# A change to a kernel

A Trainium2 kernel in raw Bass. Each change is traced through the code before it is run; then its result is given, and at the end why.

## The inputs

From the reference program:

~~~python
kernel_name = 'mk_flamingo_gated_d2_seqx_r4_0ba456'
~~~

The reference program's inputs, by name, type and shape:

~~~text
x: float32 [4, 512, 512]
ctx_512: float32 [4, 512, 128]
g_xattn: float32 [2]
g_ffn: float32 [2]
L0_xattn_Wq: float32 [128, 128]
L0_xattn_Wk: float32 [128, 128]
L0_xattn_gamma_raw: float32 []
L0_ffn_w_gate: float32 [2048, 512]
L0_ffn_w_up: float32 [2048, 512]
L0_ffn_w_down: float32 [512, 2048]
L1_xattn_Wc: float32 [512, 512]
L1_xattn_bc: float32 [512]
L1_ffn_gate_kernel: float32 [512, 8]
L1_ffn_w0_kernel: float32 [8, 512, 1024]
L1_ffn_w1_kernel: float32 [8, 512, 1024]
L1_ffn_wo_kernel: float32 [8, 1024, 512]
~~~

## The kernel

This version passes the check below. Parts that the changes do not touch are left out, as marked.

~~~python
from contextlib import ExitStack
import concourse.bass as bass
from concourse import mybir
P = 128
NB, S, D = 4, 512, 512
DC = 128
TPB = S // P
NT = NB * TPB
I = 2048
BLK = 32
TOPK = int(S * 0.3)
# ... lines 12 to 18 stand in the diff
CH = 1024
WSCALE = 64.0
# ... lines 21 to 26 left out
SIM_SCALE = 1.0 / (float(DC // 4) ** 0.5 * 4)
# ... lines 28 to 32 left out
F32, BF16, F16 = mybir.dt.float32, mybir.dt.bfloat16, mybir.dt.float16
F8, I32, U32 = mybir.dt.float8e4, mybir.dt.int32, mybir.dt.uint32
AX = mybir.AxisListType.X
def beyond(step, n):
    return not isinstance(step, int) or step > n
def bass_flamingo(nc, x, ctx_512, g_xattn, g_ffn, Wq, Wk, gamma_raw, w_gate, w_up, w_down,
                  Wc, bc, gate_kernel, w0, w1, wo, out):
    with ExitStack() as stack:
        def sb(name, shape, dt):
            return stack.enter_context(nc.sbuf_tensor(name, shape, dt))
        def sem(name):
            return stack.enter_context(nc.semaphore(name))
        PS = stack.enter_context(nc.psum_tensor("PS", [P, 8 * 512], F32))
        bank = [PS[:, i * 512:(i + 1) * 512] for i in range(8)]
        X = sb("X", [P, NT * D], F32)
# ... lines 48 to 50 left out
        ident_h = sb("ident_h", [P, P], F16)
        par = sb("par", [P, 8], F32)
        tg = sb("tg", [P, 8], F32)
        coef = sb("coef", [P, 4], F32)
        stats = sb("stats", [P, NT * 6], F32)
        lnt = sb("lnt", [P, 5, NT], F32)
        vare = sb("vare", [P, NT], F32)
# ... lines 58 to 65 stand in the diff
        id0 = sem("id0"); id_ready = sem("id_ready"); coef_ready = sem("coef_ready")
        ln_stats = sem("ln_stats"); ln_pow = sem("ln_pow"); ln_ready = sem("ln_ready")
# ... lines 68 to 70 left out
        wt_ps = sem("wt_ps"); wt_sb = sem("wt_sb")
        ht_ps = sem("ht_ps"); ht_sb = sem("ht_sb"); qk_ps = sem("qk_ps"); qk_sb = sem("qk_sb")
        sim_ps = sem("sim_ps"); sim_sb = sem("sim_sb"); sig_sb = sem("sig_sb")
        a_ready = sem("a_ready")
        at_ps = sem("at_ps"); x1_done = sem("x1_done"); lin = sem("lin")
        stored = sem("stored")
        HT, QT, KT = ([R3[:, 1024 * k + 512 * n:1024 * k + 512 * n + 512] for n in range(2)] for k in range(3))
        WQK = R3[:, 5120:5376]
        WT = R3[:, 5376:5632]
        s1 = R3[:, 5632:5648]
        s2 = R3[:, 5648:5664]
# ... lines 82 to 156 left out
        rm_done = sem("rm_done")
        st_ps = sem("st_ps"); exp_done = sem("exp_done"); pv_ps = sem("pv_ps"); sx_done = sem("sx_done"); sx_step = sem("sx_step")
# ... lines 159 to 170 stand in the diff
        LG = R2[:, 2560:2688]
# ... lines 172 to 187 stand in the diff
        wraw_in = [sem(f"wraw_in{k}") for k in range(RING)]
        cut_hi = sem("cut_hi"); cut_lo = sem("cut_lo"); gk_in = sem("gk_in")
        dz_ready = sem("dz_ready"); dhi = sem("dhi"); dlo = sem("dlo"); dzt_ps = sem("dzt_ps")
        dzt_sb = sem("dzt_sb")
        lg_ps = sem("lg_ps"); lg_sb = sem("lg_sb"); rstep = sem("rstep"); gap = sem("gap")
        gap_exp = sem("gap_exp")
# ... lines 194 to 206 stand in the diff
                engine.sem_inc(s, 1)
        def sp_load(sp):
            sp.dma_start(C[:, :].rearrange("p (b t d) -> p b t d", b=NB, t=TPB),
# ... lines 210 to 212 left out
            sp.dma_start(par[:, 0:2], g_xattn.partition_broadcast(P)).then_inc(par_in, 16)
            sp.dma_start(par[:, 2:4], g_ffn.partition_broadcast(P)).then_inc(par_in, 16)
            sp.dma_start(par[:, 4:5], gamma_raw.partition_broadcast(P)).then_inc(par_in, 16)
# ... lines 216 to 218 left out
        def pool_consts(pool):
# ... lines 220 to 222 left out
            nc.gpsimd.affine_select(out=ident[:], in_=ident[:], compare_op=ALU.not_equal, fill=1.0, base=0,
                                    pattern=[[-1, P]], channel_multiplier=1).then_inc(id0, 1)
            pool.wait_ge(id0, 3)
            nc.gpsimd.tensor_copy(ident_b[:], ident[:]).then_inc(id_ready, 1)
            nc.gpsimd.tensor_copy(ident_h[:], ident[:]).then_inc(id_ready, 1)
        def dve_moments(v, t):
            nc.vector.bn_stats(stats[:, bass.ds(t * 6, 6)], X[:, bass.ds(t * D, D)]).then_inc(ln_stats, 1)
        def ln_tiles(part):
            return slice(NT - 1, NT) if part else slice(0, NT - 1)
        def dve_ln_var(v, n, part):
            half, c, at = stats[:, :].rearrange("p (t k) -> p k t", k=6), ln_tiles(part), (2 * n + part) * 6
# ... lines 234 to 253 left out
        def pe_a(pe):
# ... lines 255 to 259 left out
            def turn(b):
                if b > 1:
                    pe.wait_ge(ht_sb, b - 1)
                for t in range(TPB):
                    mm = nc.tensor.transpose(bank[b % 2][:, t * P:(t + 1) * P],
                                             C[:, (b * TPB + t) * DC:(b * TPB + t + 1) * DC], ident[:])
                mm.then_inc(ht_ps, 1)
# ... lines 267 to 305 left out
        def act_a(act):
# ... lines 307 to 321 left out
            def similarity(b):
                for tile in range(b * TPB, (b + 1) * TPB):
                    act.wait_ge(sim_ps, tile + 1)
                    nc.scalar.activation(SIM[:, tile * S:(tile + 1) * S], bank[4 + tile % TPB], ACT.Copy,
                                         scale=SIM_SCALE).then_inc(sim_sb, 1)
# ... lines 327 to 353 left out
        def pe_search(pe):
            pe.wait_ge(id_ready, 2)
            pe.wait_ge(sim_sb, NT)
            for h in range(HALVES + 2):
                def fold(tiles, weight):
                    lo, hi = tiles
# ... lines 360 to 690 left out
            def body(i, first=False, last=False):
                chain(i, 0, i * 18 + 12)
                v.wait_ge(ib_ready, i * 2 + 1)
                if not first:
                    finish(i - 1)
                chain(i, 1, i * 18 + 18)
                v.wait_ge(ib_ready, i * 2 + 2)
                if not last:
                    prep(i + 2, i * 18 + 24)
                    v.wait_ge(zb_ready, i + 3)
# ... lines 701 to 734 left out
            def turn(i, half):
                h = 2 * i + half
                pe.wait_ge(ib_ready, h + 1)
                if beyond(h, 0):
                    pe.wait_ge(it_sb, h)
                for c in range(8):
                    mm = nc.tensor.transpose(bank[4].bitcast(BF16)[:, c * P:(c + 1) * P],
                                             bib[:, c * P:(c + 1) * P], ident_b[:])
                mm.then_inc(it_ps, 1)
            def down(i, half):
                pe.wait_ge(it_sb, 2 * i + half + 1)
                if half == 0 and beyond(i, 0):
                    pe.wait_ge(x2_done, i)
                for c in range(8):
                    k = half * 8 + c
                    mm = nc.tensor.matmul(bank[5], bit2[:, c * P:(c + 1) * P], WDT[:, k * D:(k + 1) * D],
                                          start=(k == 0), stop=(k == 15))
                mm.then_inc(down_ps if half else down_half, 1)
# ... lines 753 to 785 left out
            def zcopy(i, b):
                act.wait_ge(zt_ps, i + 1)
                if beyond(i, 1):
                    act.wait_ge(gu_ps, 8 * i - 8)
                nc.scalar.copy(bzt[b], bank[6].bitcast(BF16)[:, 0:512]).then_inc(zt_sb, 1)
# ... lines 791 to 805 left out
            def body(i, b, last=False):
                if not last:
                    norm(i + 2)
                silu(i, 1)
                icopy(i, 0)
                zcopy(i + 1, 1 - b)
                silu(i + 1, 0)
                icopy(i, 1)
# ... lines 814 to 857 left out
            def low(i):
                v.wait_ge(qhi, i + 1)
                v.wait_ge(cz_ready, i + 1)
                nc.vector.tensor_tensor(twins(qs, 1), doubled(cz), twins(qs, 0), ALU.subtract).then_inc(qlo, 1)
# ... lines 862 to 957 left out
        def act_c(act):
            def high(i):
                act.wait_ge(qlo, i)
                act.wait_ge(qt_ps, i * 2)
                xt = X[:, i * D:(i + 1) * D]
                nc.scalar.activation(twins(qs, 0), doubled(xt), ACT.Identity, bias=nmr[:, i:i + 1],
                                     scale=rstd[:, i:i + 1]).then_inc(qhi, 1)
                nc.scalar.activation(cz, xt, ACT.Identity, bias=nmr[:, i:i + 1],
                                     scale=rstd[:, i:i + 1]).then_inc(cz_ready, 1)
# ... lines 967 to 1024 left out
        def pe_c(pe):
# ... lines 1026 to 1031 left out
            def scores(n):
# ... lines 1033 to 1036 left out
                at = i // TPB * 2048 + h // 4 * 512
# ... lines 1038 to 1042 left out
            def scores_t(k):
# ... lines 1044 to 1048 left out
                at = i // TPB * 2048 + g * 512 + c * P
# ... lines 1050 to 1052 left out
            def values(k):
# ... lines 1054 to 1057 left out
                at = (i // TPB * TPB + c) * DC + g * HD
# ... lines 1059 to 1104 left out
            for i in range(NT):
                for s in range(NH):
# ... lines 1107 to 1121 left out
                    if s == 4 and i:
                        if i + 2 < NT:
                            pe.wait_ge(qt_sb, 2 * i + 6)
                        elif i > 1:
                            pe.wait_ge(wc_used, i - 1)
# ... lines 1127 to 1145 left out
            pe.wait_ge(wc_used, NT - 1)
            sums(NT - 1)
            sums_turn(NT - 1)
            spread_turn(NT - 1)
# ... lines 1150 to 1169 stand in the diff
            pool.wait_ge(const_step, 2)
            nc.gpsimd.affine_select(out=upper[:], in_=upper[:], compare_op=ALU.is_gt, fill=0.0, base=0,
                                    pattern=[[1, P]], channel_multiplier=-1).then_inc(const_step, 1)
            nc.gpsimd.iota(iot[:, 0:128], pattern=[[0, NT], [1, NE]], base=0, channel_multiplier=0).then_inc(const_step, 1)
            pool.wait_ge(const_step, 4)
        def pool_route_tables(pool):
            pool.wait_ge(dhi, NT)
# ... lines 1177 to 1189 stand in the diff
            def prep(i, b):
                if beyond(i, 1):
                    v.wait_ge(dzt_ps, i - 1)
                    v.wait_ge(dlo, i - 1)
                    v.wait_ge(dhi, i - 1)
                nc.vector.tensor_scalar(dz[b], X[:, bass.ds(i * D, D)], rstd[:, bass.ds(i, 1)], nmr[:, bass.ds(i, 1)],
                                        ALU.mult, ALU.add).then_inc(dz_ready, 1)
# ... lines 1197 to 1203 stand in the diff
                nc.vector.tensor_copy(LG[:, bass.ds(i * NE, NE)], bank[2 + b][:, 0:NE]).then_inc(lg_sb, 1)
            prep(0, 0)
# ... lines 1206 to 1219 left out
            def after(ins):
                step[0] += 1
                ins.then_inc(rstep, 1)
                v.wait_ge(rstep, step[0])
            e_of, far_e, eq, pen, oh1, oh2, l2 = rt(0), rt(4), rt(5), rt(6), rt(7), rt(8), rt(9)
            m1, m2, i1 = rt(10, 16), rt(10)[:, 16:32], rt(10)[:, 32:48]
# ... lines 1226 to 1234 stand in the diff
                after(nc.vector.tensor_tensor(te(eq), te(src), over_e(m), ALU.is_equal))
                after(nc.vector.scalar_tensor_tensor(out=pen, in0=eq, scalar=-100.0, in1=far_e, op0=ALU.mult, op1=ALU.add))
                after(nc.vector.tensor_reduce(i1, te(pen), AX, ALU.min))
# ... lines 1238 to 1241 left out
            nc.vector.tensor_tensor(dgap, m2, m1, ALU.subtract).then_inc(gap, 1)
# ... lines 1243 to 1251 left out
            for k in (1, 2, 4, 8):
                after(nc.vector.tensor_copy(other[:, 0:k * NE], cur[:, 0:k * NE]))
# ... lines 1254 to 1263 stand in the diff
                after(nc.vector.tensor_tensor(o[:, k:NE], a[:, k:NE], a[:, 0:NE - k], ALU.add))
                a, o = o, (cs2 if o is cs else cs)
            after(nc.vector.tensor_tensor(pos, cur, tot, ALU.subtract))
# ... lines 1267 to 1270 left out
            for k, oh in enumerate((oh1, oh2)):
                after(nc.vector.tensor_tensor(pick, pos, oh, ALU.mult))
# ... lines 1273 to 1290 stand in the diff
                    act.wait_ge(lg_ps, i)
                nc.scalar.copy(dzt[b], bank[b]).then_inc(dzt_sb, 1)
# ... lines 1293 to 1301 left out
            nc.scalar.activation(rt(10)[:, 64:80], rt(10)[:, 48:64], ACT.Exp).then_inc(gap_exp, 1)
        def pe_route(pe):
            pe.wait_ge(gk_in, 16)
            def turn(i, b):
                pe.wait_ge(dz_ready, i + 1)
                if beyond(i, 1):
                    pe.wait_ge(dzt_sb, i - 1)
                for k in range(4):
                    mm = nc.tensor.transpose(bank[b][:, k * P:(k + 1) * P], dz[b][:, k * P:(k + 1) * P], ident[:])
                mm.then_inc(dzt_ps, 1)
            def logits(i, b):
# ... lines 1313 to 1318 left out
                mm.then_inc(lg_ps, 1)
# ... lines 1320 to 1328 left out
            nc.tensor.matmul(bank[2][:, 0:P], upper[:], rt(11), start=True, stop=True).then_inc(count_ps, 1)
            nc.tensor.matmul(bank[3][:, 0:P], ones[:], rt(11), start=True, stop=True).then_inc(count_ps, 1)
# ... lines 1331 to 1592 stand in the diff
            pool_linear(pool)
            pool_b_weights(pool)
            pool_ln(pool, 1)
            pool_ln(pool, 2)
            pool_sums(pool)
# ... lines 1598 to 1604 stand in the diff
            act_a(act)
# ... lines 1606 to 1621 left out
        def _(v):
            count_from_one(v, lg_sb)
            dve_a(v)
# ... lines 1625 to 1632 stand in the diff
def kernel(**inputs):
# ... lines 1634 to 1649 left out
~~~

## The check

Each version is built for the chip and then run in the instruction-level simulator with its race detector on. The run must end, and the outputs must be finite and agree with the reference within bounds. A version can fail by a data race, a semaphore race, a deadlock, NaN or inf, wrong values, a read of memory that it has not written, or a refusal by the build. The simulator fills memory that was never written with NaN and refuses most reads of bytes that still belong to an earlier tile. The race detector takes semaphore waits and drains, with what follows from them, as order. Queue order serves between TensorE's matmuls and transposes, except in the row-tile case below; on another engine it does not order a compute instruction's write after an earlier compute instruction's read, whatever the distance. It also counts as data races, when nothing orders them, two engines on one PSUM bank and 32-partition quadrant, reads included; two matmuls from different row tiles of one tiling mode into one bank and quadrant; and two Pool instructions in which different Q7 cores both read or both write the same 16 partitions, the cores being counted from each operand's start partition. A wait on an engine's compute instruction covers its earlier compute instructions. Most reads of SBUF or PSUM bytes last written under another tensor's name are refused, padding included.

## Change 1, to the kernel above

~~~diff
--- before.py
+++ after.py
@@ -12,7 +12,8 @@
 NH, HD = 16, 32
 NG = 4
 NE, MLP = 8, 1024
-SLOT = 256
+SLOT = 128
+ROW = 2 * D + 4
 NSLOT = (2 * NT * P - NE) // SLOT + NE
 RING = 6
 NCH = 12
@@ -58,8 +59,9 @@
         mhalf = sb("mhalf", [P, NT], F32)
         rstd = sb("rstd", [P, NT], F32)
         nmr = sb("nmr", [P, NT], F32)
-        R1 = sb("R1", [P, 16384], F32)
-        R2 = sb("R2", [P, 12288], F32)
+        R12 = sb("R12", [P, 28672], F32)
+        R1 = R12[:, 0:16384]
+        R2 = R12[:, 16384:28672]
         R3 = sb("R3", [P, 8192], F32)
         wring = sb("wring", [P, 4 * CH], F32)
         x_in = sem("x_in"); c_in = sem("c_in"); w_in = sem("w_in"); par_in = sem("par_in")
@@ -159,12 +161,13 @@
         sum_ps = sem("sum_ps"); rs_done = sem("rs_done"); onorm = sem("onorm")
         wc_ps = sem("wc_ps"); wc_used = sem("wc_used"); cot_hi = sem("cot_hi"); cot_lo = sem("cot_lo")
         smo_sb = sem("smo_sb"); smt_ps = sem("smt_ps"); rsp_sb = sem("rsp_sb"); rst_ps = sem("rst_ps"); rcp_sb = sem("rcp_sb")
-        XS = nc.dram_tensor("slot_rows", [NSLOT * SLOT, 2 * D], F16)
-        YS = nc.dram_tensor("slot_out", [NSLOT * SLOT, D], F32)
-        zeros = R2[:, 8192:8192 + D].bitcast(F16)
+        XS = nc.dram_tensor("slot_rows", [NSLOT * SLOT, ROW // 2], I32)
+        zeros = R2[:, 8192:8192 + ROW // 2]
+        ACC = nc.dram_tensor("token_sums", [NT * P + P, D], F32)
         upper = sb("upper", [P, P], F32)
         ones = sb("ones", [P, P], F32)
-        ZHL = R1[:, 0:8192].bitcast(F16)
+        ZHL = R1[:, 0:NT * ROW // 2].bitcast(F16)
+        tags = R1[:, 0:NT * ROW // 2].rearrange("p (t n) -> p n t", t=NT)[:, D:D + 2]
         GK = R2[:, 0:32]
         dz = [R2[:, 512 + 512 * n:1024 + 512 * n] for n in range(2)]
         dzt = [R2[:, 1536 + 512 * n:2048 + 512 * n] for n in range(2)]
@@ -172,16 +175,25 @@
         rt = lambda n, w=128: R2[:, 3072 + 128 * n:3072 + 128 * n + w]
         wts = sb("wts", [P, 2, NT], F32)
         posi = sb("posi", [P, 2 * NT], I32)
-        slot_expert = sb("slot_expert", [P, 24], I32)
         iot = sb("iot", [P, 24 * 8], I32)
-        WSL = [R2[:, 0:12288].bitcast(F16), R1[:, 0:12288].bitcast(F16)]
-        ZT = [R1[:, 12288 + 1024 * n:13312 + 1024 * n].bitcast(F16) for n in range(2)]
-        zin = [R1[:, 14336 + 1024 * n:15360 + 1024 * n].bitcast(F16) for n in range(2)]
-        IH = R3[:, 0:1024].bitcast(F16)
-        IL = R3[:, 1024:2048].bitcast(F16)
-        SL = [R3[:, 2048 + 512 * n:2560 + 512 * n] for n in range(2)]
-        IT = [R3[:, 3072 + 512 * n:3584 + 512 * n] for n in range(2)]
-        ysb = [R3[:, 4096 + 1024 * n:5120 + 1024 * n] for n in range(2)]
+        WBIG = R12[:, :].bitcast(F16)
+        EVEN, ODD = 32768, 0
+        ZT = [R1[:, 12288 + 512 * n:12800 + 512 * n].bitcast(F16) for n in range(2)]
+        zin = [R1[:, 13312 + 516 * n:13312 + 516 * n + ROW // 2] for n in range(2)]
+        SIDX = R1[:, 14400:14440].bitcast(I32)
+        SWT = R1[:, 14440:14480]
+        slot_f = R1[:, 14520:14560]
+        slot_expert = R1[:, 14560:14600].bitcast(I32)
+        slot_place = R1[:, 14600:14640].bitcast(I32)
+        slots_upto = R1[:, 14640:14648].bitcast(I32)
+        turns = R1[:, 14648:14656]
+        SL = [R3[:, 512 * n:512 + 512 * n] for n in range(2)]
+        U = [R3[:, 1024 + 512 * n:1536 + 512 * n] for n in range(2)]
+        IT = [R3[:, 2048 + 512 * n:2560 + 512 * n] for n in range(2)]
+        IH = [R3[:, 3072 + 256 * n:3328 + 256 * n].bitcast(F16) for n in range(2)]
+        IL = [R3[:, 3584 + 256 * n:3840 + 256 * n].bitcast(F16) for n in range(2)]
+        ITT = [R3[:, 4096 + 512 * n:4608 + 512 * n].bitcast(F16) for n in range(2)]
+        ysb = [R3[:, 5120 + 512 * n:5632 + 512 * n] for n in range(2)]
         raw = ([wring[:, k * CH:(k + 1) * CH] for k in range(4)]
                + [R3[:, 6144 + k * CH:6144 + (k + 1) * CH] for k in range(2)])
         zero_set = sem("zero_set"); xs_zero = sem("xs_zero"); const_step = sem("const_step")
@@ -194,13 +206,11 @@
         count_ps = sem("count_ps"); placed = sem("placed"); routed = sem("routed")
         scattered = sem("scattered")
         zin_in = [sem(f"zin_in{n}") for n in range(2)]
-        slz_ps = sem("slz_ps"); slz_act = sem("slz_act"); slz_dve = sem("slz_dve"); h_ps = sem("h_ps")
-        sl_sb = sem("sl_sb"); it32 = sem("it32"); ih_sb = sem("ih_sb"); il_sb = sem("il_sb")
-        y_ps = sem("y_ps")
-        d_ps = sem("d_ps")
-        y_act = sem("y_act"); y_dve = sem("y_dve"); y_out = [sem(f"y_out{n}") for n in range(2)]
-        gathered = [sem(f"gathered{t}") for t in range(NT // 2)]
-        half_added = sem("half_added"); x4_done = sem("x4_done")
+        slz_ps = sem("slz_ps"); slz_act = sem("slz_act"); h_ps = sem("h_ps")
+        sl_sb = sem("sl_sb"); u_sb = sem("u_sb"); it32 = sem("it32"); ih_sb = sem("ih_sb"); il_sb = sem("il_sb")
+        it_turned = sem("it_turned"); itt_sb = sem("itt_sb"); d_ps = sem("d_ps")
+        tagged = sem("tagged"); y_sb = sem("y_sb")
+        x3_out = sem("x3_out"); added = sem("added")
         block = stack.enter_context(nc.Block())
         def count_from_one(engine, *sems):
             for s in sems:
@@ -1150,20 +1160,14 @@
             pe.wait_ge(rcp_sb, NT)
             project(NT - 1)
         def sp_zero(sp):
-            sp.wait_ge(zero_set, 1)
-            sp.dma_start(XS[:, :].rearrange("(p r) n -> p r n", p=P),
-                         zeros.unsqueeze(1).broadcast_to([P, NSLOT * SLOT // P, 2 * D])).then_inc(xs_zero, 16)
-        def chunk_place(w, c):
-            at = (c % 4) * 6 * CH + (c // 4) * 2 * CH
-            return w[:, at:at + CH], w[:, at + CH:at + 2 * CH]
-        def act_cut(act, s, n, c):
-            act.wait_ge(wraw_in[c % RING], s * 32 + (c // RING) * 16 + 16)
-            nc.scalar.activation(chunk_place(WSL[n], c)[0], raw[c % RING], ACT.Copy, scale=WSCALE).then_inc(cut_hi, 1)
-        def dve_cut(v, s, n, c):
-            hi, lo = chunk_place(WSL[n], c)
-            v.wait_ge(cut_hi, s * NCH + c + 1)
-            nc.vector.scalar_tensor_tensor(out=lo, in0=raw[c % RING], scalar=WSCALE, in1=hi, op0=ALU.mult,
-                                           op1=ALU.subtract).then_inc(cut_lo, 1)
+            sp.wait_ge(zero_set, 3)
+            sp.dma_start(XS[:, :].rearrange("(r p) n -> p r n", p=P),
+                         zeros.bitcast(I32).unsqueeze(1).broadcast_to([P, NSLOT * SLOT // P, ROW // 2])).then_inc(xs_zero, 16)
+        def chunk_place(e, c):
+            at = (ODD if e % 2 else EVEN) + (c % 4) * 6 * CH + (c // 4) * 2 * CH
+            return WBIG[:, at:at + CH], WBIG[:, at + CH:at + 2 * CH]
+        def chunk_landed(engine, e, c):
+            engine.wait_ge(wraw_in[c % RING], (e * NCH + c) // RING * 16 + 16)
         def pool_d_consts(pool):
             nc.gpsimd.memset(ones[:], 1.0).then_inc(const_step, 1)
             nc.gpsimd.memset(upper[:], 1.0).then_inc(const_step, 1)
@@ -1177,13 +1181,17 @@
             pool.wait_ge(lg_sb, 2)
             nc.gpsimd.tensor_copy(rt(0), iot[:, 0:128]).then_inc(const_step, 1)
             pool.wait_ge(const_step, 5)
-            nc.gpsimd.iota(iot[:, 0:64], pattern=[[0, NE], [SLOT, 8]], base=0, channel_multiplier=0).then_inc(const_step, 1)
+            nc.gpsimd.iota(iot[:, 0:128], pattern=[[0, NE], [SLOT, 16]], base=0, channel_multiplier=0).then_inc(const_step, 1)
             pool.wait_ge(const_step, 6)
-            nc.gpsimd.tensor_copy(rt(1, 64), iot[:, 0:64]).then_inc(const_step, 1)
-            pool.wait_ge(const_step, 7)
-            nc.gpsimd.iota(iot[:, 0:192], pattern=[[1, 24], [0, NE]], base=0, channel_multiplier=0).then_inc(const_step, 1)
+            nc.gpsimd.tensor_copy(rt(1), iot[:, 0:128]).then_inc(const_step, 1)
+            nc.gpsimd.iota(rt(29, 320).bitcast(I32), pattern=[[1, 40], [0, NE]], base=0, channel_multiplier=0).then_inc(const_step, 1)
             pool.wait_ge(const_step, 8)
-            nc.gpsimd.tensor_copy(rt(2, 192), iot[:, 0:192]).then_inc(const_step, 1)
+            nc.gpsimd.tensor_copy(rt(26, 320), rt(29, 320).bitcast(I32)).then_inc(const_step, 1)
+            nc.gpsimd.iota(iot[:, 128:144], pattern=[[P, NT]], base=0, channel_multiplier=1).then_inc(const_step, 1)
+            nc.gpsimd.memset(turns, 1.0).then_inc(const_step, 1)
+            pool.wait_ge(const_step, 11)
+            nc.gpsimd.memset(turns.rearrange("p (a b) -> p a b", b=2)[:, :, 1], -1.0).then_inc(const_step, 1)
+            nc.gpsimd.tensor_copy(tags[:, 0], iot[:, 128:144]).then_inc(const_step, 1)
         def dve_route(v):
             dve_ln_scale(v, 3)
             v.wait_ge(ln_ready, 4)
@@ -1197,7 +1205,7 @@
             def low(i, b):
                 v.wait_ge(dhi, i + 1)
                 v.wait_ge(dz_ready, i + 1)
-                nc.vector.tensor_tensor(ZHL[:, bass.ds(i * 1024 + 512, 512)], dz[b], ZHL[:, bass.ds(i * 1024, 512)],
+                nc.vector.tensor_tensor(ZHL[:, bass.ds(i * ROW + 512, 512)], dz[b], ZHL[:, bass.ds(i * ROW, 512)],
                                         ALU.subtract).then_inc(dlo, 1)
             def logits(i, b):
                 v.wait_ge(lg_ps, i + 2)
@@ -1226,9 +1234,9 @@
             dgap, egap, den = rt(10)[:, 48:64], rt(10)[:, 64:80], rt(10)[:, 80:96]
             both, pre, tot, inc, inc2 = rt(11), rt(12), rt(13), rt(14), rt(15)
             cmp, ns, cs, cs2, pos, pick, posf = rt(16), rt(18, 8), rt(18)[:, 8:16], rt(18)[:, 16:24], rt(19), rt(20), rt(21, 32)
-            cmp3, ef = rt(22, 192), rt(24, 24)
+            cmp3, par = rt(22, 320), rt(25, 40)
             v.wait_ge(lg_sb, NT + 1)
-            v.wait_ge(const_step, 9)
+            v.wait_ge(const_step, 13)
             after(nc.vector.tensor_scalar(far_e, e_of, 100.0, None, ALU.add))
             for src, m, oh in ((LG, m1, oh1), (l2, m2, oh2)):
                 after(nc.vector.tensor_reduce(m, te(src), AX, ALU.max))
@@ -1254,10 +1262,11 @@
                 after(nc.vector.tensor_tensor(other[:, k * NE:], cur[:, k * NE:], cur[:, 0:P - k * NE], ALU.add))
                 cur, other = other, (inc2 if other is inc else inc)
             total = cur[:, (NT - 1) * NE:]
-            c3 = cmp[:, 0:64].rearrange("p (e j) -> p e j", j=8)
-            after(nc.vector.tensor_tensor(c3, total.unsqueeze(2).broadcast_to([P, NE, 8]),
-                                          rt(1, 64).rearrange("p (e j) -> p e j", j=8), ALU.is_gt))
+            c3 = cmp.rearrange("p (e j) -> p e j", j=16)
+            after(nc.vector.tensor_tensor(c3, total.unsqueeze(2).broadcast_to([P, NE, 16]),
+                                          rt(1).rearrange("p (e j) -> p e j", j=16), ALU.is_gt))
             after(nc.vector.tensor_reduce(ns, c3, AX, ALU.add))
+            after(nc.vector.tensor_scalar(ns, ns, 1.0, None, ALU.max))
             a, o = ns, cs
             for k in (1, 2, 4):
                 after(nc.vector.tensor_copy(o[:, 0:k], a[:, 0:k]))
@@ -1273,18 +1282,22 @@
                 after(nc.vector.tensor_reduce(posf[:, k * NT:(k + 1) * NT], te(pick), AX, ALU.add))
             nc.vector.tensor_copy(posi[:], posf).then_inc(placed, 1)
             s3 = cmp3.rearrange("p (s e) -> p s e", e=NE)
-            after(nc.vector.tensor_tensor(s3, a.unsqueeze(1).broadcast_to([P, 24, NE]),
-                                          rt(2, 192).rearrange("p (s e) -> p s e", e=NE), ALU.is_le))
-            after(nc.vector.tensor_reduce(ef, s3, AX, ALU.add))
-            after(nc.vector.tensor_scalar(ef, ef, float(NE - 1), None, ALU.min))
-            nc.vector.tensor_copy(slot_expert[:], ef).then_inc(routed, 1)
+            after(nc.vector.tensor_tensor(s3, a.unsqueeze(1).broadcast_to([P, 40, NE]),
+                                          rt(26, 320).rearrange("p (s e) -> p s e", e=NE), ALU.is_le))
+            after(nc.vector.tensor_reduce(slot_f, s3[:, :, 0:NE - 1], AX, ALU.add))
+            after(nc.vector.tensor_tensor(s3, s3, turns.unsqueeze(1).broadcast_to([P, 40, NE]), ALU.mult))
+            after(nc.vector.tensor_reduce(par, s3[:, :, 0:NE - 1], AX, ALU.add))
+            after(nc.vector.tensor_scalar(par, par, float(ODD - EVEN), float(EVEN), ALU.mult, ALU.add))
+            after(nc.vector.tensor_copy(slot_place, par))
+            after(nc.vector.tensor_copy(slots_upto, a))
+            nc.vector.tensor_copy(slot_expert, slot_f).then_inc(routed, 1)
         def act_route(act):
             act.wait_ge(wct_ps, 4)
             act.dma_start(GK.rearrange("p (k e) -> p k e", e=NE),
                           gate_kernel.rearrange("(k p) e -> p k e", p=P)).then_inc(gk_in, 16)
             def high(i, b):
                 act.wait_ge(dz_ready, i + 1)
-                nc.scalar.copy(ZHL[:, bass.ds(i * 1024, 512)], dz[b]).then_inc(dhi, 1)
+                nc.scalar.copy(ZHL[:, bass.ds(i * ROW, 512)], dz[b]).then_inc(dhi, 1)
             def zcopy(i, b):
                 act.wait_ge(dzt_ps, i + 1)
                 if beyond(i, 1):
@@ -1331,262 +1344,266 @@
         def pool_scatter(pool):
             pool.wait_ge(placed, 1)
             pool.wait_ge(xs_zero, 16)
-            for t in range(NT):
-                for k in range(2):
+            for k in range(2):
+                if k:
+                    pool.wait_ge(scattered, NT * 16)
+                nc.gpsimd.tensor_copy(tags[:, 1], wts[:, k, :]).then_inc(tagged, 1)
+                pool.wait_ge(tagged, k + 1)
+                for t in range(NT):
                     c = k * NT + t
                     nc.gpsimd.indirect_dma_start(
                         out=XS[:, :], out_offset=bass.IndirectOffsetOnAxis(ap=posi[:, c:c + 1], axis=0),
-                        in_=ZHL[:, t * 1024:(t + 1) * 1024], in_offset=None).then_inc(scattered, 16)
-        def sp_slots(sp):
-            w0_c = w0.rearrange("e (k p) m -> (e k) p m", p=P)
-            w1_c = w1.rearrange("e (k p) m -> (e k) p m", p=P)
-            wo_c = wo.rearrange("e (k c p) m -> (e k) p c m", p=P, c=2)
-            def expert_of(s):
-                return sp.value_load(slot_expert[0:1, bass.ds(s, 1)], min_val=0, max_val=NE - 1)
-            def load(e, s, c):
-                if beyond(s, 0) or c >= RING:
-                    sp.wait_ge(cut_lo, s * NCH + c - RING + 1)
-                r = c % RING
-                if c < 8:
-                    sp.dma_start(raw[r], (w0_c if c < 4 else w1_c)[bass.ds(e * 4 + c % 4, 1)].rearrange(
-                        "a p m -> p (a m)")).then_inc(wraw_in[r], 16)
-                else:
-                    sp.dma_start(raw[r].rearrange("p (c m) -> p c m", c=2),
-                                 wo_c[bass.ds(e * 4 + c % 4, 1)].rearrange("a p c m -> p (a c) m")).then_inc(wraw_in[r], 16)
-            def rows(s, n):
-                sp.dma_start(zin[n].rearrange("p (t n) -> p t n", t=2),
-                             XS[bass.ds(s * SLOT, SLOT), :].rearrange("(t p) n -> p t n", p=P)).then_inc(zin_in[n], 16)
-            def store(s, n):
-                sp.wait_ge(y_act, s + 1)
-                sp.wait_ge(y_dve, s + 1)
-                sp.dma_start(YS[bass.ds(s * SLOT, SLOT), :].rearrange("(t p) n -> p t n", p=P),
-                             ysb[n].rearrange("p (t n) -> p t n", t=2)).then_inc(y_out[n], 16)
-            sp.wait_ge(routed, 1)
-            e = expert_of(0)
-            for c in range(NCH):
-                load(e, 0, c)
-            sp.wait_ge(scattered, 2 * NT * 16)
-            rows(0, 0)
-            rows(1, 1)
-            e = expert_of(1)
-            for c in range(NCH):
-                load(e, 1, c)
-            def turn(s, n):
-                e = expert_of(s)
-                for c in range(6):
-                    load(e, s, c)
-                store(s - 2, n)
-                sp.wait_ge(slz_ps, s - 1)
-                rows(s, n)
-                for c in range(6, NCH):
-                    load(e, s, c)
-            with sp.Fori(2, NSLOT - 1, 2) as s:
-                turn(s, 0)
-                turn(s + 1, 1)
-            turn(NSLOT - 1, 0)
-            store(NSLOT - 2, 1)
-            store(NSLOT - 1, 0)
+                        in_=ZHL[:, t * ROW:(t + 1) * ROW].bitcast(I32), in_offset=None).then_inc(scattered, 16)
+        def sp_x3(sp):
+            sp.wait_ge(wc_used, NT)
+            for b in range(NB):
+                sp.dma_start(ACC[b * S:(b + 1) * S, :].rearrange("(t p) d -> p t d", p=P),
+                             X[:, b * TPB * D:(b + 1) * TPB * D].rearrange("p (t d) -> p t d", t=TPB)).then_inc(x3_out, 16)
+        def sp_experts(sp):
+            sp.wait_ge(lg_ps, 2)
+            for e in range(NE):
+                for c in range(NCH):
+                    n = e * NCH + c
+                    if n >= RING:
+                        sp.wait_ge(cut_lo, n - RING + 1)
+                    r = c % RING
+                    if c < 8:
+                        sp.dma_start(raw[r], (w0 if c < 4 else w1)[e, (c % 4) * P:(c % 4 + 1) * P, :]).then_inc(wraw_in[r], 16)
+                    else:
+                        sp.dma_start(raw[r].rearrange("p (c m) -> p c m", c=2),
+                                     wo[e, (c % 4) * 2 * P:(c % 4 + 1) * 2 * P, :].rearrange(
+                                         "(c p) m -> p c m", p=P)).then_inc(wraw_in[r], 16)
+        PARTS = ((0, 0), (0, 1), (1, 0))
         def pe_slots(pe):
+            def weights(place, at):
+                return WBIG[:, bass.ds(place + at, 512)]
             def zturn(s, n):
                 pe.wait_ge(zin_in[n], (s - n) * 8 + 16)
                 pe.wait_ge(slz_act, s)
-                pe.wait_ge(slz_dve, s)
-                for hl in range(2):
-                    for k in range(4):
-                        for t in range(2):
-                            at = t * 1024 + hl * 512 + k * P
-                            mm = nc.tensor.transpose(bank[4 + hl].bitcast(F16)[:, k * SLOT + t * P:k * SLOT + (t + 1) * P],
-                                                     zin[n][:, at:at + P], ident_h[:])
+                for c in range(8):
+                    mm = nc.tensor.transpose(bank[5].bitcast(F16)[:, c * P:(c + 1) * P],
+                                             zin[n].bitcast(F16)[:, c * P:(c + 1) * P], ident_h[:])
                 mm.then_inc(slz_ps, 1)
-            def hidden(s, n, j):
-                if j == 0:
-                    pe.wait_ge(cut_lo, s * NCH + 8)
-                    pe.wait_ge(slz_act, s + 1)
-                    pe.wait_ge(slz_dve, s + 1)
-                if beyond(s, 0) or j >= 2:
-                    pe.wait_ge(it32, s * 4 + j - 1)
-                w, z = WSL[n], ZT[n]
-                for m in range(2):
-                    c = 2 * j + m
-                    for g in range(2):
-                        for k in range(4):
-                            for pw, pz in ((0, 0), (0, 1), (1, 0)):
-                                at = k * 6 * CH + g * 2 * CH + pw * CH + c * P
-                                mm = nc.tensor.matmul(bank[2 * (j % 2) + m][:, g * SLOT:(g + 1) * SLOT], w[:, at:at + P],
-                                                      z[:, pz * 1024 + k * SLOT:pz * 1024 + (k + 1) * SLOT],
-                                                      start=(k == 0 and pw == 0 and pz == 0),
-                                                      stop=(k == 3 and pw == 1))
-                mm.then_inc(h_ps, 1)
-            def down(s, n, j):
-                pe.wait_ge(il_sb, s * 4 + j + 1)
-                pe.wait_ge(cut_lo, s * NCH + 8 + j + 1)
-                if j == 0:
-                    pe.wait_ge(y_act, s)
-                    pe.wait_ge(y_dve, s)
-                w = WSL[n]
-                for m in range(2):
-                    c = 2 * j + m
-                    for t in range(2):
-                        for src, pw in ((IH, 0), (IL, 0), (IH, 1)):
-                            at = (c // 2) * 6 * CH + 4 * CH + pw * CH + (c % 2) * D
-                            mm = nc.tensor.matmul(bank[6 + t], src[:, c * SLOT + t * P:c * SLOT + (t + 1) * P],
-                                                  w[:, at:at + D], start=(c == 0 and src is IH and pw == 0),
-                                                  stop=(c == 7 and pw == 1))
-                mm.then_inc(y_ps if j == 3 else d_ps, 1)
-            def body(s, n, last):
-                hidden(s, n, 1)
-                down(s, n, 0)
+            def hidden(s, n, half, place, steps):
+                for i in steps:
+                    g, k, (pw, pz) = i // 12, i % 12 // 3, PARTS[i % 3]
+                    if i % 12 == 0 and beyond(s, 0):
+                        pe.wait_ge(u_sb if g else sl_sb, s * 2 + half - 1)
+                    at = k * 6 * CH + g * 2 * CH + pw * CH + half * 512
+                    mm = nc.tensor.matmul(bank[2 * half + g], ZT[n][:, (4 * pz + k) * P:(4 * pz + k + 1) * P],
+                                          weights(place, at), start=(i % 12 == 0), stop=(i % 12 == 11))
+                    if i % 12 == 11:
+                        mm.then_inc(h_ps, 1)
+            def turn(s, half):
+                pe.wait_ge(il_sb, s * 2 + half + 1)
+                if beyond(s, 0):
+                    pe.wait_ge(itt_sb, s * 2 + half - 1)
+                for c in range(8):
+                    src = (IL if c // 4 else IH)[half]
+                    mm = nc.tensor.transpose(bank[6 + half].bitcast(F16)[:, c * P:(c + 1) * P],
+                                             src[:, c % 4 * P:(c % 4 + 1) * P], ident_h[:])
+                mm.then_inc(it_turned, 1)
+            def down(s, half, place):
+                pe.wait_ge(itt_sb, s * 2 + half + 1)
+                if half == 0 and beyond(s, 0):
+                    pe.wait_ge(y_sb, s)
+                for i in range(12):
+                    c, (pw, pz) = half * 4 + i // 3, PARTS[i % 3]
+                    at = (c // 2) * 6 * CH + 4 * CH + pw * CH + (c % 2) * D
+                    mm = nc.tensor.matmul(bank[4], ITT[half][:, (4 * pz + c % 4) * P:(4 * pz + c % 4 + 1) * P],
+                                          weights(place, at), start=(half == 0 and i == 0), stop=(half == 1 and i == 11))
+                mm.then_inc(d_ps, 1)
+            def slot(s, n, expert, place, before, last):
+                pe.wait_ge(slz_act, s + 1)
+                pe.wait_ge(cut_lo, expert * NCH + 8)
+                hidden(s, n, 0, place, range(0, 16))
+                if before is not None:
+                    turn(s - 1, 1)
+                hidden(s, n, 0, place, range(16, 24))
+                if before is not None:
+                    down(s - 1, 1, before)
+                hidden(s, n, 1, place, range(0, 16))
+                turn(s, 0)
+                hidden(s, n, 1, place, range(16, 24))
                 if not last:
                     zturn(s + 1, 1 - n)
-                hidden(s, n, 2)
-                down(s, n, 1)
-                hidden(s, n, 3)
-                down(s, n, 2)
-                if not last:
-                    hidden(s + 1, 1 - n, 0)
-                down(s, n, 3)
+                pe.wait_ge(cut_lo, expert * NCH + 12)
+                down(s, 0, place)
+            def expert_of(s):
+                return pe.value_load(slot_expert[0:1, bass.ds(s, 1)], min_val=0, max_val=NE - 1)
+            def place_of(s):
+                return pe.value_load(slot_place[0:1, bass.ds(s, 1)], min_val=0, max_val=EVEN)
             pe.wait_ge(routed, 1)
             zturn(0, 0)
-            hidden(0, 0, 0)
-            body(0, 0, False)
-            body(1, 1, False)
-            with pe.Fori(2, NSLOT - 1, 2) as s:
-                body(s, 0, False)
-                body(s + 1, 1, False)
-            body(NSLOT - 1, 0, True)
-        def two(ap):
-            return ap.rearrange("p (m c) -> p m c", m=2)
+            slot(0, 0, 0, EVEN, None, False)
+            before = EVEN
+            for s in (1, 2):
+                place = place_of(s)
+                slot(s, s % 2, expert_of(s), place, before, False)
+                before = place
+            with pe.Fori(3, NSLOT - 4, 2) as s:
+                before, place = place_of(s - 1), place_of(s)
+                slot(s, 1, expert_of(s), place, before, False)
+                after = place_of(s + 1)
+                slot(s + 1, 0, expert_of(s + 1), after, place, False)
+            before = place_of(NSLOT - 5)
+            for s in range(NSLOT - 4, NSLOT):
+                place = place_of(s)
+                slot(s, s % 2, expert_of(s), place, before, s == NSLOT - 1)
+                before = place
+            turn(NSLOT - 1, 1)
+            down(NSLOT - 1, 1, before)
         def act_slots(act):
-            def zcopy(s, n):
+            def first_cut(c):
+                chunk_landed(act, 0, c)
+                nc.scalar.activation(chunk_place(0, c)[0], raw[c % RING], ACT.Copy, scale=WSCALE).then_inc(cut_hi, 1)
+            def rows(s, n):
+                act.dma_start(zin[n].bitcast(I32), XS[bass.ds(s * SLOT, SLOT), :]).then_inc(zin_in[n], 16)
+            def zcopy(s, n, more):
                 act.wait_ge(slz_ps, s + 1)
                 if beyond(s, 1):
                     act.wait_ge(h_ps, s * 4 - 4)
-                nc.scalar.copy(ZT[n][:, 0:1024], bank[4].bitcast(F16)).then_inc(slz_act, 1)
-            def cuts(s, n, cs):
-                for c in cs:
-                    act_cut(act, s, n, c)
-            def pair(s, j, cut=None):
-                b, q = j % 2, s * 4 + j
-                act.wait_ge(h_ps, q + 1)
-                if beyond(q, 1):
-                    act.wait_ge(it32, q - 1)
-                nc.scalar.activation(two(SL[b]), two(PS[:, 1024 * b:1024 * b + 1024])[:, :, 0:SLOT], ACT.Silu,
-                                     scale=1.0 / WSCALE).then_inc(sl_sb, 1)
-                if cut:
-                    cuts(*cut, (3 * j,))
-                act.wait_ge(it32, q + 1)
-                act.wait_ge(y_ps, s)
-                nc.scalar.copy(IH[:, 512 * j:512 * j + 512], IT[b]).then_inc(ih_sb, 1)
-                if cut:
-                    cuts(*cut, (3 * j + 1, 3 * j + 2))
-            def out_copy(s, n):
-                act.wait_ge(y_ps, s + 1)
+                nc.scalar.copy(ZT[n], bank[5].bitcast(F16)).then_inc(slz_act, 1)
+                if more:
+                    act.wait_ge(tagged, s * 2 + 4)
+                    rows(s + 2, n)
+            def gate(s, half):
+                act.wait_ge(h_ps, s * 4 + 2 * half + 1)
+                if beyond(s, 0):
+                    act.wait_ge(it32, s * 2 + half - 1)
+                nc.scalar.activation(SL[half], bank[2 * half], ACT.Silu, scale=1.0 / WSCALE).then_inc(sl_sb, 1)
+            def up(s, half):
+                act.wait_ge(h_ps, s * 4 + 2 * half + 2)
+                nc.scalar.activation(U[half], bank[2 * half + 1], ACT.Copy, scale=1.0 / WSCALE).then_inc(u_sb, 1)
+            def high(s, half):
+                act.wait_ge(it32, s * 2 + half + 1)
+                if beyond(s, 0):
+                    act.wait_ge(it_turned, s * 2 + half - 1)
+                nc.scalar.copy(IH[half], IT[half]).then_inc(ih_sb, 1)
+            def turned(s, half):
+                act.wait_ge(it_turned, s * 2 + half + 1)
+                if beyond(s, 0):
+                    act.wait_ge(d_ps, s * 2 + half - 1)
+                nc.scalar.copy(ITT[half], bank[6 + half].bitcast(F16)).then_inc(itt_sb, 1)
+            def weigh(s, n):
+                act.wait_ge(d_ps, s * 2 + 2)
+                act.wait_ge(tagged, s * 2 + 4)
                 if beyond(s, 1):
-                    act.wait_ge(y_out[n], (s - n) * 8)
-                nc.scalar.copy(ysb[n][:, 0:512], bank[6]).then_inc(y_act, 1)
-            def body(s, n, left):
-                for j in range(1, 4):
-                    pair(s, j, (s + 1, 1 - n) if left else None)
-                    if left and j == 2:
-                        zcopy(s + 1, 1 - n)
-                out_copy(s, n)
-                if left:
-                    pair(s + 1, 0, (s + 2, n) if left > 1 else None)
-            cuts(0, 0, range(NCH))
-            zcopy(0, 0)
-            pair(0, 0, (1, 1))
-            body(0, 0, 3)
-            body(1, 1, 3)
-            with act.Fori(2, NSLOT - 3, 2) as s:
-                body(s, 0, 3)
-                body(s + 1, 1, 3)
-            body(NSLOT - 3, 0, 2)
-            body(NSLOT - 2, 1, 1)
-            body(NSLOT - 1, 0, 0)
-        def dve_slots(v):
-            def zcopy(s, n):
-                v.wait_ge(slz_ps, s + 1)
-                if beyond(s, 1):
-                    v.wait_ge(h_ps, s * 4 - 4)
-                nc.vector.tensor_copy(ZT[n][:, 1024:2048], bank[5].bitcast(F16)).then_inc(slz_dve, 1)
-            def pair(s, j, cut=None):
-                b, q = j % 2, s * 4 + j
-                v.wait_ge(sl_sb, q + 1)
-                if beyond(q, 1):
-                    v.wait_ge(ih_sb, q - 1)
-                    v.wait_ge(il_sb, q - 1)
-                nc.vector.scalar_tensor_tensor(out=two(IT[b]), in0=two(PS[:, 1024 * b:1024 * b + 1024])[:, :, SLOT:512],
-                                               scalar=1.0 / WSCALE, in1=two(SL[b]), op0=ALU.mult,
-                                               op1=ALU.mult).then_inc(it32, 1)
-                if cut:
-                    dve_cut(v, *cut, 3 * j)
-                v.wait_ge(ih_sb, q + 1)
-                v.wait_ge(it32, q + 1)
-                v.wait_ge(y_ps, s)
-                nc.vector.tensor_tensor(IL[:, 512 * j:512 * j + 512], IT[b], IH[:, 512 * j:512 * j + 512],
-                                        ALU.subtract).then_inc(il_sb, 1)
-                if cut:
-                    dve_cut(v, *cut, 3 * j + 1)
-                    dve_cut(v, *cut, 3 * j + 2)
-            def out_copy(s, n):
-                v.wait_ge(y_ps, s + 1)
-                if beyond(s, 1):
-                    v.wait_ge(y_out[n], (s - n) * 8)
-                nc.vector.tensor_copy(ysb[n][:, 512:1024], bank[7]).then_inc(y_dve, 1)
-            def body(s, n, left):
-                for j in range(1, 4):
-                    pair(s, j, (s + 1, 1 - n) if left else None)
-                    if left and j == 2:
-                        zcopy(s + 1, 1 - n)
-                out_copy(s, n)
-                if left:
-                    pair(s + 1, 0, (s + 2, n) if left > 1 else None)
+                    act.wait_ge(added, (s - 1) * 16)
+                nc.scalar.activation(ysb[n], bank[4], ACT.Copy, scale=SWT[:, bass.ds(s, 1)]).then_inc(y_sb, 1)
+            def slot(s, n, first, last, more):
+                gate(s, 0)
+                if not first:
+                    turned(s - 1, 1)
+                up(s, 0)
+                high(s, 0)
+                if not first:
+                    weigh(s - 1, 1 - n)
+                gate(s, 1)
+                turned(s, 0)
+                up(s, 1)
+                if not last:
+                    zcopy(s + 1, 1 - n, more)
+                high(s, 1)
+            act.wait_ge(routed, 1)
             for c in range(NCH):
-                dve_cut(v, 0, 0, c)
-            zcopy(0, 0)
-            pair(0, 0, (1, 1))
-            body(0, 0, 3)
-            body(1, 1, 3)
-            with v.Fori(2, NSLOT - 3, 2) as s:
-                body(s, 0, 3)
-                body(s + 1, 1, 3)
-            body(NSLOT - 3, 0, 2)
-            body(NSLOT - 2, 1, 1)
-            body(NSLOT - 1, 0, 0)
-        def pool_gather(pool):
-            pool.wait_ge(y_out[0], (NSLOT + 1) // 2 * 16)
-            pool.wait_ge(y_out[1], NSLOT // 2 * 16)
-            for t in range(NT):
-                for k in range(2):
-                    nc.gpsimd.indirect_dma_start(
-                        out=R1[:, (2 * t + k) * D:(2 * t + k + 1) * D], out_offset=None, in_=YS[:, :],
-                        in_offset=bass.IndirectOffsetOnAxis(ap=posi[:, k * NT + t:k * NT + t + 1], axis=0)
-                    ).then_inc(gathered[t // 2], 16)
-        def dve_combine(v):
-            for t in range(NT):
-                xt = X[:, t * D:(t + 1) * D]
-                v.wait_ge(gathered[t // 2], 64)
-                nc.vector.scalar_tensor_tensor(out=xt, in0=R1[:, 2 * t * D:(2 * t + 1) * D], scalar=wts[:, 0, t:t + 1],
-                                               in1=xt, op0=ALU.mult, op1=ALU.add).then_inc(half_added, 1)
-                v.wait_ge(half_added, t + 1)
-                nc.vector.scalar_tensor_tensor(out=xt, in0=R1[:, (2 * t + 1) * D:(2 * t + 2) * D],
-                                               scalar=wts[:, 1, t:t + 1], in1=xt, op0=ALU.mult,
-                                               op1=ALU.add).then_inc(x4_done, 1)
+                first_cut(c)
+            act.wait_ge(scattered, 2 * NT * 16)
+            rows(0, 0)
+            rows(1, 1)
+            zcopy(0, 0, True)
+            for s in range(3):
+                slot(s, s % 2, s == 0, False, True)
+            with act.Fori(3, NSLOT - 4, 2) as s:
+                slot(s, 1, False, False, True)
+                slot(s + 1, 0, False, False, True)
+            for s in range(NSLOT - 4, NSLOT):
+                slot(s, s % 2, False, s == NSLOT - 1, s + 3 < NSLOT)
+            turned(NSLOT - 1, 1)
+            weigh(NSLOT - 1, 0)
+        def dve_experts(v):
+            def high(e, c):
+                chunk_landed(v, e, c)
+                nc.vector.tensor_scalar(chunk_place(e, c)[0], raw[c % RING], WSCALE, None, ALU.mult).then_inc(cut_hi, 1)
+            def low(e, c):
+                hi, lo = chunk_place(e, c)
+                chunk_landed(v, e, c)
+                v.wait_ge(cut_hi, e * NCH + c + 1)
+                nc.vector.scalar_tensor_tensor(out=lo, in0=raw[c % RING], scalar=WSCALE, in1=hi, op0=ALU.mult,
+                                               op1=ALU.subtract).then_inc(cut_lo, 1)
+            for c in range(NCH):
+                low(0, c)
+            v.wait_ge(scattered, 2 * NT * 16)
+            for e in range(1, NE):
+                if e > 1:
+                    slots = v.value_load(slots_upto[0:1, e - 2:e - 1], min_val=1, max_val=NSLOT)
+                    v.wait_ge(d_ps, slots * 2)
+                high(e, 0)
+                for c in range(1, NCH):
+                    high(e, c)
+                    low(e, c - 1)
+                low(e, NCH - 1)
+        def pool_slots(pool):
+            def tag(s):
+                z = zin[s % 2]
+                pool.wait_ge(zin_in[s % 2], s // 2 * 16 + 16)
+                nc.gpsimd.tensor_copy(SIDX[:, s:s + 1], z[:, D:D + 1]).then_inc(tagged, 1)
+                nc.gpsimd.tensor_copy(SWT[:, s:s + 1], z[:, D + 1:D + 2]).then_inc(tagged, 1)
+            def product(s, half):
+                q = s * 2 + half
+                pool.wait_ge(sl_sb, q + 1)
+                pool.wait_ge(u_sb, q + 1)
+                if s:
+                    pool.wait_ge(ih_sb, q - 1)
+                    pool.wait_ge(il_sb, q - 1)
+                nc.gpsimd.tensor_tensor(IT[half], SL[half], U[half], ALU.mult).then_inc(it32, 1)
+            def low(s, half):
+                q = s * 2 + half
+                pool.wait_ge(ih_sb, q + 1)
+                pool.wait_ge(it32, q + 1)
+                if s:
+                    pool.wait_ge(it_turned, q - 1)
+                nc.gpsimd.tensor_tensor(IL[half], IT[half], IH[half], ALU.subtract).then_inc(il_sb, 1)
+            def add(s):
+                pool.wait_ge(y_sb, s + 1)
+                pool.wait_ge(tagged, s * 2 + 4)
+                if s:
+                    pool.wait_ge(added, s * 16)
+                else:
+                    pool.wait_ge(x3_out, NB * 16)
+                nc.gpsimd.indirect_dma_start(
+                    out=ACC[:, :], out_offset=bass.IndirectOffsetOnAxis(ap=SIDX[:, s:s + 1], axis=0),
+                    in_=ysb[s % 2], in_offset=None, compute_op=ALU.add).then_inc(added, 16)
+            pool.wait_ge(routed, 1)
+            tag(0)
+            for s in range(NSLOT):
+                product(s, 0)
+                low(s, 0)
+                if s:
+                    add(s - 1)
+                product(s, 1)
+                if s + 1 < NSLOT:
+                    tag(s + 1)
+                low(s, 1)
+            add(NSLOT - 1)
         @block.sync
         def _(sp):
             sp_load(sp)
             sp_zero(sp)
             sp_weights(sp)
             sp_c(sp)
-            sp_slots(sp)
+            sp_x3(sp)
+            sp_experts(sp)
+            sp.wait_ge(added, NSLOT * 16)
             for b in range(NB):
-                sp.wait_ge(x4_done, (b + 1) * TPB)
-                sp.dma_start(out[b].rearrange("(t p) d -> p t d", p=P),
-                             X[:, b * TPB * D:(b + 1) * TPB * D].rearrange("p (t d) -> p t d", t=TPB)).then_inc(stored, 16)
+                sp.dma_start(out[b], ACC[b * S:(b + 1) * S, :]).then_inc(stored, 16)
             sp.wait_ge(stored, NB * 16)
         @block.gpsimd
         def _(pool):
-            nc.gpsimd.memset(zeros, 0.0).then_inc(zero_set, 1)
+            nc.gpsimd.memset(zeros[:, 0:D], 0.0).then_inc(zero_set, 1)
+            nc.gpsimd.iota(iot[:, 190:192], pattern=[[0, 2]], base=NT * P, channel_multiplier=1).then_inc(zero_set, 1)
+            pool.wait_ge(zero_set, 2)
+            nc.gpsimd.tensor_copy(zeros[:, D:ROW // 2], iot[:, 190:192]).then_inc(zero_set, 1)
             pool_consts(pool)
             pool_d_consts(pool)
             pool_ln(pool, 0)
@@ -1598,7 +1615,7 @@
             pool_ln(pool, 3)
             pool_route_tables(pool)
             pool_scatter(pool)
-            pool_gather(pool)
+            pool_slots(pool)
         @block.scalar
         def _(act):
             count_from_one(act, wtr_sb)
@@ -1625,8 +1642,7 @@
             dve_b(v)
             dve_c(v)
             dve_route(v)
-            dve_slots(v)
-            dve_combine(v)
+            dve_experts(v)
 _INS = ['x', 'ctx_512', 'g_xattn', 'g_ffn', 'L0_xattn_Wq', 'L0_xattn_Wk', 'L0_xattn_gamma_raw', 'L0_ffn_w_gate',
         'L0_ffn_w_up', 'L0_ffn_w_down', 'L1_xattn_Wc', 'L1_xattn_bc', 'L1_ffn_gate_kernel', 'L1_ffn_w0_kernel',
         'L1_ffn_w1_kernel', 'L1_ffn_wo_kernel']
~~~

### Trace

1. The hunks, in the diff's order.
   - SLOT becomes 128 and ROW 1028, so NSLOT = 4088//128 + 8 = 39.
   - R1 and R2 become views of one tensor, R12.
   - XS becomes I32 rows of 514 words, YS goes, and DRAM ACC [2176, 512] is new. zeros grows to 514 words, and tags is two columns per ZHL row.
   - WBIG, ZT, zin, SIDX, SWT, slot tables and R3 buffers get new places; new semaphores include tagged, y_sb, x3_out and added.
   - `sp_zero` and `chunk_place` are rewritten, and `chunk_landed` is new. Route tables count const_step to 13.
   - Routing gives slot_expert, slot_place and slots_upto.
   - Scatter writes weight tags. SP stores X into ACC and streams all experts.
   - PE, ACT, DVE and Pool slot code is new. Pool accumulates into ACC, and SP copies ACC to out.

2. Space and views. R12 holds 28672 words, as R1 plus R2 did. EVEN = 32768 halves is word 16384. The largest weight read starts at 32768 + 18432 + 4096 + 1024 + 512 = 56832 and ends at 57344, the exact width. ODD covers words 0..12287; ZT starts at 12288, zin ends at 14342, and the small tables end at 14656. R3 work ends at 6144, where raw begins. One name, R12, covers all bitcasts of R1 and R2. This closes.

3. Constants. const_step is 4 after `pool_d_consts`. Copy rt(0) makes 5, iota 6, copy rt(1) 7, iota rt(29) 8, copy rt(26) 9, iota 10, memset 11, then the wait for 11, memset 12 and tags copy 13. DVE waits for 13. rt(22) spans 5888..6208, rt(25) 6272..6312, rt(26) 6400..6720 and rt(29) 6784..7104, with no overlap. zero_set reaches 3 only after the pad values are copied.

4. Routing. Total 4096 over 8 experts, with at least one slot each, gives at most 39 slots. Sixteen thresholds cover 2048 tokens. Summing seven comparisons gives experts 0..7; the alternating sum is 1 for odd experts and 0 for even ones, so `par` becomes 0 or 32768. Each step of the slot tables before the last copy passes through `after`, and routed follows the last copy. The local `par` hides the outer one inside `dve_route`; no printed line there needs the outer.

5. Scatter. Are tags overwritten during DMAs? At k = 1 Pool waits scattered ≥ 256, which is all sixteen, before rewriting the weight column. tagged reaches 2. wts is written in lines left out; the old combine used it without 1/WSCALE on a raw PSUM copy, so the new `scale=SWT` keeps the same scaling.

6. Expert stream. For chunk n, SP waits cut_lo ≥ n−5, and each raw semaphore is awaited at n//6*16+16. ACT gives cut_hi 1..12; DVE has waited for 12 before its own `high(1,0)`, so the two increments do not mix. Expert 1 overwrites ZHL only after scattered ≥ 512. Expert 2 waits d_ps ≥ 2·slots_upto[0]: `down(s,1)` supplies the even count, though it runs inside slot s+1. That slot needs expert 1 at most, already cut. No cycle.

7. SP starts raw loads after lg_ps ≥ 2. The logits loop waits i+2 for tile i, so 2 means tile 0's logits; PE, ACT and DVE have then left stage C. Stage C's own use of these ring bytes stands in lines left out, and nothing printed contradicts the order.

8. Slot pipeline, s = 0, 1, 20 and 38. `hidden(s,half)` waits sl_sb or u_sb ≥ 2s+half−1, the exact prior reader of its bank. At s = 20, half 1, it needs 40, given in slot 19. h_ps is 4s+1..4s+4 in order. Does `turn(s-1,1)` block? It needs il_sb ≥ 2s from the preceding slot. `down(s-1,1)` needs itt_sb ≥ 2s; ACT supplies it after `gate(s,0)`, whose matmul is already issued. `down(s,0)` waits y_sb ≥ s from `weigh(s-1)`, before `gate(s,1)`. Waits agree. At s = 38, `last` skips the turn, and the tail does turn 38 and down 38.

9. Row loads. tagged is 2s+4 after `tag(s)`. `zcopy(s)` waits slz_ps s+1 and that count before `rows(s+2)`, so PE and Pool have both read zin. ACT loops 3..34, then 35..38; the last `more` is at s = 35 and loads row set 38. ZT reuse waits h_ps ≥ 4s−4. Closed.

10. Banks: hidden uses 0..3, output 4, z turn 5, and IT turns 6 and 7. Each f16 turn of 8·128 fills 2 KiB. Accumulation in bank 4 has one start, and no other group shares the bank. Pool operands lie in SBUF. `ACT.Copy` takes a [P,1] scale; the Trainium skill's page "ScalarE: Activation LUTs" allows pointer scales generally, with no exception stated.

11. Accumulating DMA. Are two adds in flight together? `add(s)` waits added ≥ 16s, and ysb reuse waits (s−1)·16. Within one slot, real tokens are distinct, and pads have index 2048+p through the `(r p)` layout, so no duplicate arises. This meets the uniqueness and waiting rules of the Trainium skill's page "DMA: Bandwidth & Descriptors".

12. Who writes the destination bytes first? `compute_op=ALU.add` reads ACC before writing; the same page says the accumulate reads its destination and writes later. ACC is new, so lines unchanged by the diff cannot name it. Its writers are `sp_x3`, which stores `ACC[b * S:(b + 1) * S, :]` for b = 0..3, rows 0..2047, and the adds themselves. Rows 2048..2175 get no initial store.

13. Are those rows reached? XS has 39·128 = 4992 rows and routing fills 4096. The remaining 896 keep the tags 2048+p from iota `base=NT * P`. SIDX takes these, so pad adds read rows 2048..2175, each for the first time while unwritten. The read holds NaN; NaN plus the zero product is NaN, written back. The final copies take only rows 0..2047, so no output sees it. Whether the simulator objects to an accumulate's destination read is the uncertain part; by the stated check, it is a read of unwritten memory on every schedule.

14. Weighing. Order, counts, banks and values of the new pipeline close. The only fault found is the certain read of ACC's spare rows, harmless to the real output. It is forecast as an unwritten-memory read, with a large chance that the accumulate's destination is left unchecked and the version passes.

Verdict before the run: it reads memory that it has not written, or goes out of bounds (chance of passing: 48 in 100).

### Result

The version passed the check. It also gave the right result on a Trainium2 chip.

## Why change 1 passed

A near version produced NaN or inf:

~~~text
NonfiniteError: R12 has 3 nan elements, 0.002279912451361868%
~~~

From that version to this one (the hunks that bear on the fault; 5 others are left out):

~~~diff
--- before.py
+++ after.py
@@ -161,7 +162,7 @@
         wc_ps = sem("wc_ps"); wc_used = sem("wc_used"); cot_hi = sem("cot_hi"); cot_lo = sem("cot_lo")
         smo_sb = sem("smo_sb"); smt_ps = sem("smt_ps"); rsp_sb = sem("rsp_sb"); rst_ps = sem("rst_ps"); rcp_sb = sem("rcp_sb")
-        XS = nc.dram_tensor("slot_rows", [NSLOT * SLOT, ROW], F16)
+        XS = nc.dram_tensor("slot_rows", [NSLOT * SLOT, ROW // 2], I32)
         zeros = R2[:, 8192:8192 + ROW // 2]
-        rows_out = out.rearrange("b s d -> (b s) d")
+        ACC = nc.dram_tensor("token_sums", [NT * P + P, D], F32)
         upper = sb("upper", [P, P], F32)
         ones = sb("ones", [P, P], F32)
@@ -1353,9 +1354,9 @@
                     nc.gpsimd.indirect_dma_start(
                         out=XS[:, :], out_offset=bass.IndirectOffsetOnAxis(ap=posi[:, c:c + 1], axis=0),
-                        in_=ZHL[:, t * ROW:(t + 1) * ROW], in_offset=None).then_inc(scattered, 16)
+                        in_=ZHL[:, t * ROW:(t + 1) * ROW].bitcast(I32), in_offset=None).then_inc(scattered, 16)
         def sp_x3(sp):
             sp.wait_ge(wc_used, NT)
             for b in range(NB):
-                sp.dma_start(out[b].rearrange("(t p) d -> p t d", p=P),
+                sp.dma_start(ACC[b * S:(b + 1) * S, :].rearrange("(t p) d -> p t d", p=P),
                              X[:, b * TPB * D:(b + 1) * TPB * D].rearrange("p (t d) -> p t d", t=TPB)).then_inc(x3_out, 16)
         def sp_experts(sp):
@@ -1458,5 +1459,5 @@
                 nc.scalar.activation(chunk_place(0, c)[0], raw[c % RING], ACT.Copy, scale=WSCALE).then_inc(cut_hi, 1)
             def rows(s, n):
-                act.dma_start(zin[n].bitcast(F16), XS[bass.ds(s * SLOT, SLOT), :]).then_inc(zin_in[n], 16)
+                act.dma_start(zin[n].bitcast(I32), XS[bass.ds(s * SLOT, SLOT), :]).then_inc(zin_in[n], 16)
             def zcopy(s, n, more):
                 act.wait_ge(slz_ps, s + 1)
~~~

The riskiest place is the row format: one 1028-half row holds F16 data plus two fp32 tags. This version moves it as integers: `XS = nc.dram_tensor("slot_rows", [NSLOT * SLOT, ROW // 2], I32)`, `in_=ZHL[:, t * ROW:(t + 1) * ROW].bitcast(I32)` and `zin[n].bitcast(I32)`.

The near version used F16 there. Its message gives 3 NaN as 0.00227991%, so 131584 elements were examined: 128 × 1028, exactly one F16 row tile of `R12`. The low half of an fp32 weight in `tags[:, 1]` reads as an F16 NaN or inf when its five exponent bits are ones, about one in 32, or roughly four in 128 weights. Index tags up to 2047 have no such halves, nor do this version's pad tags up to 2175. The likely reader is the first scatter; the `zin` load has the same shape.

The rule is inferred from the message and its element count: operands are checked for NaN in the dtype of their view. The F16 transposes stay clear, since `range(8)` stops at half 1024, before the tags. A plain same-dtype F16 DMA would probably carry these bits intact on a chip (near version, not run there).

The trace in hindsight. The forecast in step 14 and the verdict is wrong, and both rest on step 13. Step 12 rightly found that the spare rows of `ACC` get no initial store; step 13 then held that an accumulate's read of them is "a read of unwritten memory on every schedule". The pass refutes only the forecast that the check reports this read; the printed lines do not say why it goes unreported. The code did show containment: pads carry 2048+p, and `ACC[b * S:(b + 1) * S, :]` copies only rows 0 to 2047 out. The trace noted this but gave it too little weight. The passing version does have the unwritten rows; they never reach `out`.

Step 5 checked the ordering of the tag rewrite and the scaling of the weights. No step asked in which dtype the fp32 tags pass through the DMAs, the one place where a near version broke. The `.bitcast(I32)` on the scatter source would have shown both the danger and its closure. The recounted slot bound 39, the last row load 38 and the weight end 57344 stand.

To carry over. When fp32 fields are packed into rows of F16, check the dtype of every view that moves or reads the whole row, because raw fp32 halves can be NaN in F16. When an accumulate touches unwritten spare rows, trace whether they can reach an output and treat the checker's verdict on them as uncertain.
